# A change to a kernel

A Trainium2 kernel in raw Bass. Each change is traced through the code before it is run; then its result is given, and at the end why.

## The inputs

From the reference program:

~~~python
kernel_name = 'mk_macaron_d1_jaxref_r4_7e7b45'
_drawn_inputs = setup_inputs
def setup_inputs(seed: int=0):
    np.random.seed(seed)
    _w = jnp.asarray
    def _L0_attn_setup():
        import jax, jax.numpy as jnp
        import numpy as np
        DT = 0.01
        DAMP_MIN = 0.0005
        BATCH, SEQ, D_IN, N_STATE = (16, 512, 256, 128)
        key = jax.random.key(seed)
        k1, k2, k3, k4, k5 = jax.random.split(key, 5)
        u = jax.random.normal(k1, (BATCH, SEQ, D_IN), jnp.float32)
        A_real = jnp.minimum(jax.random.normal(k2, (N_STATE,), jnp.float32) * 0.1 - DAMP_MIN, -DAMP_MIN)
        A_imag = jax.random.normal(k3, (N_STATE,), jnp.float32)
        B = jax.random.normal(k4, (N_STATE, D_IN), jnp.float32) * 0.02
        C = jax.random.normal(k5, (D_IN, N_STATE), jnp.float32) * 0.02
        return {'u': u, 'A_real': A_real, 'A_imag': A_imag, 'B': B, 'C': C}
    _L0_attn_in = _L0_attn_setup()
    def _L0_ffn_setup():
        import jax, jax.numpy as jnp
        import numpy as np
        B, S, D, E, F = (2, 512, 256, 8, 1024)
        key = jax.random.key(seed)
        ks = jax.random.split(key, 4)
        return {'hidden_states': jax.random.normal(ks[0], (B, S, D), dtype=jnp.float32), 'Wr': jax.random.normal(ks[1], (D, E), dtype=jnp.float32) * (1.0 / np.sqrt(D)), 'W1': jax.random.normal(ks[2], (E, D, F), dtype=jnp.float32) * (1.0 / np.sqrt(D)), 'b1': jnp.zeros((E, F), dtype=jnp.float32), 'W2': jax.random.normal(ks[3], (E, F, D), dtype=jnp.float32) * (1.0 / np.sqrt(F)), 'b2': jnp.zeros((E, D), dtype=jnp.float32)}
    _L0_ffn_in = _L0_ffn_setup()
    _d = {'L0_attn_u': _L0_attn_in['u'], 'L0_attn_A_real': _L0_attn_in['A_real'], 'L0_attn_A_imag': _L0_attn_in['A_imag'], 'L0_attn_B': _L0_attn_in['B'], 'L0_attn_C': _L0_attn_in['C'], 'L0_ffn_Wr': _L0_ffn_in['Wr'], 'L0_ffn_W1': _L0_ffn_in['W1'], 'L0_ffn_b1': _L0_ffn_in['b1'], 'L0_ffn_W2': _L0_ffn_in['W2'], 'L0_ffn_b2': _L0_ffn_in['b2']}
    _x0 = _d['L0_attn_u']
    _d['L0_attn_u'] = jax.random.normal(jax.random.fold_in(jax.random.key(seed), 1), (1, 4096, 256), dtype=_x0.dtype)
    del _x0
    return _d
def setup_inputs(seed=0):
    import zlib
    import numpy as np
    out = dict(_drawn_inputs(seed))
    spreads = {'L0_ffn_b1': (0.0, 0.279), 'L0_ffn_b2': (0.0, 0.1)}
    factors = {}
    for name, (base, spread) in spreads.items():
        noise = np.random.default_rng([zlib.crc32(name.encode()), seed]).standard_normal(out[name].shape)
        drawn = base * np.exp(spread * noise) if base else spread * noise
        out[name] = jnp.asarray(drawn.astype(out[name].dtype))
    for name, factor in factors.items():
        out[name] = (out[name] * factor).astype(out[name].dtype)
    return out
~~~

## The kernel

This version passes the check below. Parts that the changes do not touch are left out, as marked.

~~~python
import math
from contextlib import ExitStack
import concourse.bass as bass
from concourse import mybir
F32 = mybir.dt.float32
F16 = mybir.dt.float16
BF16 = mybir.dt.bfloat16
I32 = mybir.dt.int32
U32 = mybir.dt.uint32
U8 = mybir.dt.uint8
ALU = mybir.AluOpType
ACT = mybir.ActivationFunctionType
AX = mybir.AxisListType.X
ABSMAX = bass.bass_isa.ReduceOp.absmax
P = 128
T = 4096
D = 256
DC = D // P
E = 8
F = 1024
FC = F // P
N = 128
NJ = T // P
CH = 512
CT = CH // P
NC = T // CH
NT = NJ + E - 1
NTE = NT + NT % 2
STEP = P // E
PAIRS = 2
RW = D + 2
NB = E + 1
GR = 8
RING = 6
EPS = 1e-5
DT = 0.01
BIG = 8192.0
SX = 2.0 ** 10
TOP = 2.0 ** 14
HB = float(D)
EXPONENT = 0x7F800000
TINY = 1e-30
WE = DC * F
WB = 2 * WE * 2
LAG = 4
NW = 2 * E
FIRST_LOW = NW - 3
COLUMNS = (NJ + 2, NT - 1)
class Chain:
    def __init__(self, engine, sem):
        self.engine, self.sem, self.n = engine, sem, 0
    def link(self, instruction):
        instruction.then_inc(self.sem, 1)
        self.n += 1
        self.engine.wait_ge(self.sem, self.n)
def macaron(nc, A):
    u, out = A["L0_attn_u"][0], A["out"][0]
    x1_dram = nc.dram_tensor("x_after_ffn1", [T, RW], F32, kind="Internal").ap()
    rec_dram = {ph: nc.dram_tensor(f"records_{ph}", [T, 4], F32, kind="Internal").ap() for ph in (1, 2)}
    x2_dram = nc.dram_tensor("x_after_ssm", [T, D], F32, kind="Internal").ap()
    ctx = ExitStack()
    with ctx:
        def sb(name, shape, dt=F32):
            return ctx.enter_context(nc.sbuf_tensor(name, shape, dt))
        def sem(name):
            return ctx.enter_context(nc.semaphore(name))
        ARENA = 15872
# ... lines 68 to 72 left out
        ident = sb("ident", [P, P])
        earlier = sb("earlier", [P, P], BF16)
# ... lines 75 to 85 left out
        b1t = sb("b1t", [P, E * FC])
# ... lines 87 to 89 left out
        rho = sb("rho", [P, 1])
        state = sb("state", [P, 2])
        wsum = sb("wsum", [P, NW])
        bound = sb("bound", [P, NW + E])
        wmag = bound[:, 0:NW]
        wscale = sb("wscale", [P, NW])
        gtop = sb("gtop", [P, 1])
        gall = sb("gall", [P, NW + E])
        xscale = sb("xscale", [P, E])
        hpow = sb("hpow", [P, E])
        hscale = sb("hscale", [P, E])
        inv1 = sb("inv1", [P, E])
        inv2 = sb("inv2", [P, E])
# ... lines 103 to 106 left out
        m2 = sb("m2", [P, NJ])
        sorti = sb("sorti", [P, NT, 3], I32)
        eid = sb("eid", [P, NT], I32)
        def view(at, *shape, dt=F32):
            size = 1
            for s in shape:
                size *= s
            words = size // 2 if dt in (F16, BF16) else size
            assert at + words <= ARENA
            a = big[:, 2 * E * WB + 4 * at:2 * E * WB + 4 * (at + words)].bitcast(dt)
            names = "abcd"[:len(shape)]
            if len(shape) == 1:
                return a
            return a.rearrange("p (" + " ".join(names) + ") -> p " + " ".join(names),
                               **{n: s for n, s in zip(names, shape)})
        xall = view(0, NC, CT, D)
        xt = [view(8192 + k * DC * CH, DC, CH) for k in range(2)]
# ... lines 124 to 127 left out
        gbc = view(12608, P)
        onesf = view(13120, P)
# ... lines 130 to 142 left out
        og = [view(6144 + k * RW, RW) for k in range(2)]
        xg = [view(8192 + k * D, D) for k in range(RING)]
        xng = [view(9728 + k * D, D) for k in range(2)]
        xts = [view(10240 + k * 256, 2, DC, P, dt=F16) for k in range(2)]
        outcols = [view(6912 + k * D, DC, P) for k in range(2)]
        xs = view(0, NJ, RW)
        uns = [view(NJ * RW + k * CT * D, CT, D) for k in range(2)]
# ... lines 150 to 158 left out
        recf = sb("recf", [P, RING, 4])
# ... lines 160 to 166 left out
        banks = ctx.enter_context(nc.psum_tensor("banks", [P, 8 * 512], F32))
        bank = [banks[:, 512 * k:512 * (k + 1)] for k in range(8)]
# ... lines 169 to 176 left out
        par_sb = sem("par_sb")
# ... lines 178 to 181 left out
        ext_t = sem("ext_t")
# ... lines 183 to 191 left out
        w_sum = sem("w_sum")
        w_sc = sem("w_sc")
        w_hi = sem("w_hi")
        w_lo = sem("w_lo")
        g_in = sem("g_in")
        owners = sem("owners")
        g_t = sem("g_t")
        g_max = sem("g_max")
        g_all = sem("g_all")
        inv_done = sem("inv_done")
        S = {}
        for ph in (1, 2):
            S[ph] = {k: sem(f"{k}_{ph}") for k in (
                "diff exps onehot counts slots vids rec_ready rec_stored vals row rowused sorted_sb sorted_all b2in xn turned "
                "xt_hi xt m1 gelu h_hi hsplit m2 o_chain o").split()}
            S[ph]["gath"] = [sem(f"gath{k}_{ph}") for k in range(RING)]
            S[ph]["scat"] = [sem(f"scat{k}_{ph}") for k in range(RING)]
        s_load = [sem(f"s_load{k}") for k in range(NC)]
# ... lines 210 to 221 left out
        def slot(q):
            return order[q]
        def width(q):
            return P if slot(q) < NJ else STEP * (NT - slot(q))
        def by_columns(q):
            return q >= 0 and COLUMNS[0] <= slot(q) < COLUMNS[1]
        def nth_by_columns(ph, q):
            return (ph - 1) * (COLUMNS[1] - COLUMNS[0]) + sum(by_columns(k) for k in range(q + 1))
        def in_slot(k):
            return len(range(k, NT, RING))
        def weight_parts(e, which):
            a = big[:, (2 * e + which) * WB:(2 * e + which + 1) * WB].bitcast(F16)
            if which == 0:
                a = a.rearrange("p (h w) -> p h w", h=2)
            else:
                a = a.rearrange("p (f h d) -> p h f d", f=FC, h=2)
            return a[:, 0], a[:, 1]
        def raw(e, which):
            a = big[:, (2 * e + which + LAG) * WB:(2 * e + which + LAG + 1) * WB].bitcast(F32)
            return a if which == 0 else a.rearrange("p (f d) -> p f d", f=FC)
        braw = view(14336, D)
        craw = view(14592, DC, N)
        b1raw = view(14848, P)[0:E * FC]
        araw = sb("araw", [P, 2])
        NPAR = 6
        BATCHES = ((0, 1), (1, 3), (3, 5), (5, NC))
        block = ctx.enter_context(nc.Block())
        @block.sync
        def _(sp):
            def load_x(c):
                sp.dma_start(xall[:, c], u_chunks[c]).then_inc(xload[c], 16)
# ... lines 253 to 258 left out
            def load_weights(n):
# ... lines 260 to 264 left out
                W = (W1, W2)[which]
# ... lines 266 to 284 left out
            def load_b2(ph):
                if ph == 1:
                    sp.wait_ge(S[ph]["sorted_sb"], 1)
                    sp.wait_ge(w_lo, FIRST_LOW + 2)
                else:
                    sp.wait_ge(s_stored[0], 16 * (NC // 2))
                    sp.wait_ge(s_sq, NC // 2)
                sp.dma_start(b2b, A["L0_ffn_b2"].rearrange("e d -> (e d)").partition_broadcast(P)) \
                    .then_inc(S[ph]["b2in"], 16)
            def store_records(ph):
                sp.wait_ge(S[ph]["rec_ready"], 1)
                sp.dma_start(rec_dram[ph].rearrange("(p j) k -> p j k", p=P), records[:]).then_inc(S[ph]["rec_stored"], 16)
            store_records(1)
            load_b2(1)
            for k in range(RING):
                sp.wait_ge(S[1]["scat"][k], 16 * in_slot(k))
            for c in range(NC):
                sp.dma_start(xs[:, c * CT:(c + 1) * CT, :], x1_chunks[c]).then_inc(s_load[c], 16)
            for c in range(NC):
                sp.wait_ge(s_x2, c + 1)
                sp.dma_start(x2_chunks[c], xs[:, c * CT:(c + 1) * CT, 0:D]).then_inc(s_stored[2 * c // NC], 16)
                if c == NC - 2:
                    load_b2(2)
            store_records(2)
            for k in range(RING):
                sp.wait_ge(S[2]["scat"][k], 16 * in_slot(k))
        @block.gpsimd
        def _(pool):
# ... lines 313 to 333 left out
            def ffn(ph, src, dst):
                s = S[ph]
                table = src
                pool.wait_ge(s["sorted_sb"], 1)
                if ph == 2:
                    for k in range(2):
                        pool.wait_ge(s_stored[k], 16 * (NC // 2))
                def fetch(q):
                    k = q % RING
                    if q >= RING:
                        pool.wait_ge(s["o"], q - RING + 1)
                    for to, source, index in ((xg[k], table, 0), (recf[:, k, :], rec_dram[ph], 1)):
                        if index == 1 and q == 0:
                            pool.wait_ge(s["sorted_all"], 1)
                            pool.wait_ge(s["rec_stored"], 16)
                        pool.indirect_dma_start(to, None, source, bass.IndirectOffsetOnAxis(
                            ap=sorti[:, slot(q), index:index + 1].bitcast(U32), axis=0)).then_inc(s["gath"][k], 16)
                def scatter(q):
                    pool.wait_ge(s["o"], q + 1)
                    pool.indirect_dma_start(dst, bass.IndirectOffsetOnAxis(ap=sorti[:, slot(q), 2:3].bitcast(U32), axis=0),
                                            og[q % 2] if ph == 1 else og[q % 2][:, 0:D], None, bounds_check=T - 1, oob_is_err=False) \
                        .then_inc(s["scat"][q % RING], 16)
                for q in range(RING):
                    fetch(q)
                for q in range(NT):
                    scatter(q)
                    if q + RING < NT:
                        fetch(q + RING)
# ... lines 362 to 373 left out
            def second_norm(of):
                chain.link(pool.tensor_scalar(m2[:, of], m2[:, of], 1.0 / D, EPS, ALU.mult, ALU.add))
                chain.link(pool.tensor_tensor(rstd[:, of], m2[:, of], mhalf[:, of], ALU.pow))
                pool.tensor_tensor(shift[:, of], nmean[:, of], rstd[:, of], ALU.mult).then_inc(s_nb2, 1)
# ... lines 378 to 402 left out
        def _(act):
# ... lines 404 to 410 left out
            def row_sums(e, which):
# ... lines 412 to 414 left out
                n = 2 * e + which
                if n:
                    act.wait_ge(w_sum, n)
                act.activation(to, src, ACT.Abs, accum_out=wsum[:, n:n + 1]).then_inc(w_sum, 1)
            def high_part(e, which):
                hi, lo = weight_parts(e, which)
                n = 2 * e + which
                act.wait_ge(w_sc, e + 1)
                if e >= 2:
                    act.wait_ge(w_lo, n - LAG + 1 if n + 1 < NW else FIRST_LOW + 1)
                act.activation(hi, raw(e, which), ACT.Copy, scale=wscale[:, n:n + 1]).then_inc(w_hi, 1)
            def odds(ph):
                act.wait_ge(S[ph]["diff"], 1)
                act.activation(rt[1], rt[0], ACT.Exp, bias=ln2[:, 0:1]).then_inc(S[ph]["exps"], 1)
# ... lines 429 to 468 left out
            def ffn(ph):
                s = S[ph]
                if ph == 2:
                    act.activation(spare[:], mhalf[:, 0:1], ACT.Gelu)
                def norm(q):
                    if q >= 2:
                        act.wait_ge(s["turned"], q - 1)
                    act.wait_ge(s["gath"][q % RING], q // RING * 32 + 32)
                    w = width(q)
                    act.activation(xng[q % 2][0:w], xg[q % RING][0:w], ACT.Identity, bias=recf[0:w, q % RING, 0:1],
                                   scale=recf[0:w, q % RING, 1:2]).then_inc(s["xn"], 1)
                experts = {}
                def high_x(q):
                    if q == 0:
                        act.wait_ge(owners, ph)
                        act.wait_ge(inv_done, 1)
                    e = experts[q] = act.value_load(eid[0:1, slot(q):slot(q) + 1], min_val=0, max_val=E - 1)
                    act.wait_ge(s["turned"], q + 1)
                    if q >= 2:
                        act.wait_ge(s["xt"], q - 1)
                        act.wait_ge(s["m1"], q * 2 - 2)
                    src = bank[6 + q % 2][:, 0:DC * P].rearrange("p (c t) -> p c t", c=DC)[:, :, 0:width(q)]
                    act.activation(xts[q % 2][:, 0, :, 0:width(q)], src, ACT.Copy, scale=xscale[:, bass.ds(e, 1)]).then_inc(s["xt_hi"], 1)
                def copy_columns(q):
                    w = width(q)
                    act.wait_ge(cols_done, nth_by_columns(ph, q))
                    src = bank[4 + q % 2][:, D:2 * D].rearrange("p (c t) -> p c t", c=DC)[:, :, 0:w]
                    act.copy(outcols[q % 2][:, :, 0:w], src).then_inc(cols_out, 1)
                norm(0)
                high_x(0)
                norm(1)
                if ph == 1:
                    act.activation(spare[:], mhalf[:, 0:1], ACT.Gelu)
                high_x(1)
                if ph == 1:
                    high_part(7, 1)
                norm(2)
                for q in range(NT):
                    e = experts[q]
                    for half in range(2):
                        act.wait_ge(s["m1"], q * 2 + half + 1)
                        if half == 0 and q >= 2:
                            act.wait_ge(s["hsplit"], q * 2 - 2)
                        for f in range(half * 4, half * 4 + 4):
                            src = bank[2 * (q % 2) + half][:, (f % 4) * P:(f % 4) * P + width(q)]
                            last = act.activation(hb[q % 2][:, f, 0:width(q)], src, ACT.Gelu,
                                                  bias=b1t[:, bass.ds(e * FC + f, 1)], scale=inv1[:, bass.ds(e, 1)])
                        last.then_inc(s["gelu"], 1)
                    if by_columns(q - 1):
                        copy_columns(q - 1)
                    if q + 2 < NT:
                        high_x(q + 2)
                    if q + 3 < NT:
                        norm(q + 3)
            ffn(1)
# ... lines 524 to 568 left out
        def _(dve):
# ... lines 570 to 598 left out
                last.then_inc(a_moments, 1)
            def weight_scales(e):
                two = slice(2 * e, 2 * e + 2)
                dve.wait_ge(w_sum, 2 * e + 2)
                link(dve.tensor_scalar(wsum[:, two], wsum[:, two], TINY, 1.0 / TOP, ALU.max, ALU.mult))
                link(dve.tensor_scalar(wmag[:, two].bitcast(I32), wsum[:, two].bitcast(I32), EXPONENT, None,
                                       ALU.bitwise_and))
                dve.reciprocal(wscale[:, two], wmag[:, two]).then_inc(w_sc, 1)
            def low_part(e, which):
                hi, lo = weight_parts(e, which)
                n = 2 * e + which
                dve.wait_ge(w_hi, n + 1)
                dve.scalar_tensor_tensor(lo, raw(e, which), wscale[:, n:n + 1], hi, ALU.mult, ALU.subtract) \
                    .then_inc(w_lo, 1)
            def parameters():
                dve.wait_ge(par_t, 1)
                for c in range(DC):
                    dve.scalar_tensor_tensor(wrc[:, c, 0:E], bank[5][:, E * FC:E * FC + E], -1.0 / D, wr[:, c, :], ALU.mult,
                                             ALU.add).then_inc(par_sb, 1)
                link(dve.tensor_copy(b1t[:], bank[5][:, 0:E * FC]))
                link(dve.tensor_reduce(bound[:, NW:NW + E], b1t[:].rearrange("p (e c) -> p e c", c=FC), AX, ALU.max,
                                       apply_absolute_value=True))
                dve.tensor_copy(bt[:], bank[4][:, 0:DC * N].rearrange("p (c n) -> p c n", c=DC))
                dve.tensor_copy(ct[:, 0:D], bank[4][:, DC * N:DC * N + D]).then_inc(par_sb, 1)
            def readout_of_x():
                dve.wait_ge(ext_t, 1)
                dve.tensor_copy(ct[:, D:D + NB], bank[7][:, 0:NB])
# ... lines 626 to 656 left out
                tmp = aa[:, part, :]
                link(dve.tensor_scalar(tmp, turn[:, col_b, :], col(15), None, ALU.mult))
                link(dve.scalar_tensor_tensor(back[:, part, :], turn[:, col_a, :], col(14), tmp, ALU.mult, how))
            def bounds_up():
                dve.wait_ge(g_t, 1)
                link(dve.tensor_reduce(gtop[0:NW + E, :], bank[7][0:NW + E, 0:P], AX, ALU.max))
                dve.tensor_scalar(gbc[0:NW + E, :], onesf[0:NW + E, :], gtop[0:NW + E, :], None, ALU.mult) \
                    .then_inc(g_max, 1)
            def product_scales():
                of = lambda t, k: t[:, 0:NW].rearrange("p (e k) -> p k e", k=2)[:, k, :]
                dve.wait_ge(g_all, 1)
                link(dve.tensor_copy(gall[:], bank[7][:, 256:256 + NW + E]))
                dve.tensor_scalar(inv1[:], of(gall, 0), 1.0 / SX, None, ALU.mult)
                link(dve.scalar_tensor_tensor(hpow[:], of(gall, 0), 2 * HB * TOP, gall[:, NW:NW + E], ALU.mult, ALU.add))
                link(dve.tensor_scalar(hpow[:].bitcast(I32), hpow[:].bitcast(I32), EXPONENT, None, ALU.bitwise_and))
                link(dve.scalar_tensor_tensor(inv2[:], of(gall, 1), 1.0 / TOP, hpow[:], ALU.mult, ALU.mult))
                link(dve.reciprocal(gall[:], gall[:]))
                link(dve.scalar_tensor_tensor(xscale[:], of(wmag, 0), SX, of(gall, 0), ALU.mult, ALU.mult))
                dve.scalar_tensor_tensor(hscale[:], of(wmag, 1), TOP, of(gall, 1), ALU.mult, ALU.mult)
                link(dve.reciprocal(hpow[:], hpow[:]))
                dve.tensor_tensor(hscale[:], hscale[:], hpow[:], ALU.mult).then_inc(inv_done, 1)
            je = lambda a: a.rearrange("p (j e) -> p j e", e=E)
            ej = lambda a: a.rearrange("p (e j) -> p e j", e=E)
            swap = lambda a: a.rearrange("p (e j) -> p j e", e=E)
# ... lines 681 to 765 left out
            def route_sorted(ph):
                s = S[ph]
                dve.wait_ge(s["rowused"], NJ // GR)
                number = bank[1][:, 0:NT]
                upper, empty, token, high = (view(12928 + NTE * k, NT) for k in range(4))
                dve.tensor_scalar(empty, number, 0.0, BIG, ALU.is_equal, ALU.mult)
                link(dve.tensor_scalar(upper, number, 0.0, None, ALU.is_gt))
                link(dve.tensor_tensor(token, number, upper, ALU.subtract))
                link(dve.scalar_tensor_tensor(token, token, float(T // 2), empty, ALU.add, ALU.add))
                dve.tensor_scalar(sorti[:, :, 0], token, float(T - 1), None, ALU.min).then_inc(s["sorted_sb"], 1)
                dve.wait_ge(s["sorted_sb"], 1)
                dve.tensor_scalar(sorti[:, :, 1], sorti[:, :, 0], P - 1, 5, ALU.bitwise_and, ALU.arith_shift_left)
                dve.tensor_copy(sorti[:, :, 2], token)
                link(dve.tensor_scalar(high.bitcast(I32), sorti[:, :, 0], 7, None, ALU.arith_shift_right))
                dve.tensor_tensor(sorti[:, :, 1], sorti[:, :, 1], high.bitcast(I32), ALU.add).then_inc(s["sorted_all"], 1)
            def ffn(ph):
# ... lines 782 to 784 left out
                def expert_of(q):
                    experts[q] = dve.value_load(eid[0:1, slot(q):slot(q) + 1], min_val=0, max_val=E - 1)
                def split_x(q):
                    w = width(q)
                    src = bank[6 + q % 2][:, 0:DC * P].rearrange("p (c t) -> p c t", c=DC)[:, :, 0:w]
                    sc = xscale[:, bass.ds(experts[q], 1)]
                    dve.wait_ge(s["xt_hi"], q + 1)
                    dve.scalar_tensor_tensor(xts[q % 2][:, 1, :, 0:w], src, sc, xts[q % 2][:, 0, :, 0:w], ALU.mult, ALU.subtract) \
                        .then_inc(s["xt"], 1)
                def split_h(q):
                    sc = hscale[:, bass.ds(experts[q], 1)]
                    if by_columns(q - 2):
                        dve.wait_ge(cols_done, nth_by_columns(ph, q - 2))
                    elif q >= 2:
                        dve.wait_ge(s["m2"], q - 1)
                    for half in range(2):
                        f = slice(4 * half, 4 * half + 4)
                        dve.wait_ge(s["gelu"], q * 2 + half + 1)
                        of = slice(0, width(q))
                        dve.tensor_scalar(hs[q % 2][:, 0, f, of], hb[q % 2][:, f, of], sc, None, ALU.mult) \
                            .then_inc(s["h_hi"], 1)
                        dve.wait_ge(s["h_hi"], q * 2 + half + 1)
                        dve.scalar_tensor_tensor(hs[q % 2][:, 1, f, of], hb[q % 2][:, f, of], sc,
                                                 hs[q % 2][:, 0, f, of], ALU.mult, ALU.subtract).then_inc(s["hsplit"], 1)
                def result(q):
                    e = experts[q]
                    if q == 0:
                        dve.wait_ge(s["b2in"], 16)
                    dve.wait_ge(s["m2"], q + 1)
                    if q >= 2:
                        dve.wait_ge(s["scat"][(q - 2) % RING], (q - 2) // RING * 16 + 16)
                    w = width(q)
                    o, acc = og[q % 2][0:w, 0:D], bank[4 + q % 2][0:w, 0:D]
                    i2 = inv2[0:w, bass.ds(e, 1)]
                    dve.scalar_tensor_tensor(o, acc, i2, b2b[0:w, bass.ds(e * D, D)], ALU.mult, ALU.add) \
                        .then_inc(s["o_chain"], 1)
                    dve.wait_ge(s["o_chain"], q + 1)
                    last = dve.scalar_tensor_tensor(o, o, recf[0:w, q % RING, 2:3], xg[q % RING][0:w], ALU.mult, ALU.add)
                    if ph == 1:
                        link(last)
                        link(dve.bn_stats(stats[0:w, q % 2, :], o))
                        last = dve.bn_aggr(og[q % 2][0:w, D:D + 2], stats[0:w, q % 2, :])
                    last.then_inc(s["o"], 1)
# ... lines 828 to 833 left out
                split_x(1)
                if ph == 1:
                    low_part(7, 1)
                split_h(0)
                for q in range(NT):
                    if q + 2 < NT:
                        split_x(q + 2)
                    if by_columns(q - 1):
                        result(q - 1)
                    if q + 1 < NT:
# ... lines 844 to 861 left out
            def scores_of_x():
                dve.wait_ge(a_lg, NC)
                link(dve.tensor_copy(logits[:], bank[6][:, 0:NJ * E].rearrange("p (j e) -> p j e", e=E)))
# ... lines 865 to 904 left out
            route_sorted(1)
            weight_scales(7)
            dve.wait_ge(w_sc, E)
            dve.sem_inc(g_in, 1)
            bounds_up()
            low_part(6, 0)
            product_scales()
            low_part(7, 0)
            ffn(1)
            both = lambda a: a.unsqueeze(1).to_broadcast([P, 2, CH])
# ... lines 915 to 976 left out
        def _(pe):
# ... lines 978 to 986 left out
            def turn_rows(src, to, done):
                for d in range(DC):
                    for i in range(CT):
                        last = pe.transpose(to[d][:, i * P:(i + 1) * P], src[:, i, d * P:(d + 1) * P], ident[:])
                last.then_inc(done, 1)
            def idle(times, to):
                for _ in range(times):
                    pe.matmul(to[:, 0:P], ident[:], iota_r[:], start=True, stop=True)
            def entry_turn(c):
                pe.wait_ge(xload[c], 16)
                if c >= 2:
                    pe.wait_ge(a_xt, c - 1)
                turn_rows(xall[:, c], bank[2 * (c % 2):2 * (c % 2) + 2], a_t)
            entry_turn(0)
            for c in range(NC):
                if c + 1 < NC:
                    entry_turn(c + 1)
                if c == 0:
                    pe.wait_ge(par_sb, DC)
                    for d in range(DC):
                        last = pe.matmul(bank[7][:, 0:NB], craw[:, d, :], wrc[:, d, :], start=(d == 0), stop=(d == DC - 1))
                    last.then_inc(ext_t, 1)
                pe.wait_ge(a_xt, c + 1)
                for i in range(CT):
                    at = (c * CT + i) * E
                    for d in range(DC):
                        last = pe.matmul(bank[6][:, at:at + E], xt[c % 2][:, d, i * P:(i + 1) * P], wrc[:, d, 0:E],
                                         start=(d == 0), stop=(d == DC - 1))
                last.then_inc(a_lg, 1)
            def largest_bounds():
                pe.wait_ge(g_in, 1)
                pe.transpose(bank[7][0:NW + E, 0:P], bound[:], ident[:]).then_inc(g_t, 1)
                pe.wait_ge(g_max, 1)
                pe.matmul(bank[7][:, 256:256 + NW + E], gbc[0:NW + E, :], ident[0:NW + E, 0:NW + E], start=True,
                          stop=True).then_inc(g_all, 1)
            def route(ph):
                s = S[ph]
                onehot = rt[3][:, 0:E * NJ // 2].bitcast(BF16)
                pe.wait_ge(s["onehot"], 1)
                if ph == 1:
                    pe.wait_ge(par_sb, 1 + DC)
                by_expert = onehot.rearrange("p (j e) -> p e j", e=E)
                counted = [bank[0][:, 256 * k:256 * k + 256].rearrange("p (e j) -> p e j", e=E) for k in range(2)]
                pe.matmul(counted[0], earlier[:], by_expert, start=True, stop=True)
                pe.matmul(counted[1], ones[:], by_expert, start=True, stop=True).then_inc(s["counts"], 1)
                if ph == 2:
                    idle(18, bank[2])
                pe.wait_ge(s["vals"], 1)
                for g in range(NJ // GR):
                    pe.wait_ge(s["row"], g + 1)
                    for j in range(GR * g, GR * g + GR):
                        last = pe.matmul(bank[1][:, 0:NTE], onerow[:, j, :], sval[:, j, :], start=(j == 0), stop=(j == NJ - 1))
                    last.then_inc(s["rowused"], 1)
                if ph == 2:
                    idle(12, bank[2])
            def ffn(ph):
                s = S[ph]
                def turn_tile(q):
                    pe.wait_ge(s["xn"], q + 1)
                    if q >= 2:
                        pe.wait_ge(s["xt"], q - 1)
                    w = width(q)
                    for d in range(DC):
                        last = pe.transpose(bank[6 + q % 2][:, d * P:d * P + w], xng[q % 2][0:w, d * P:(d + 1) * P],
                                            ident[0:w, 0:w])
                    last.then_inc(s["turned"], 1)
                def weights_of(q):
                    return pe.snap(pe.value_load(eid[0:1, slot(q):slot(q) + 1], min_val=0, max_val=E - 1) * (2 * WB))
                def product1(q, w, meanwhile=None):
                    pe.wait_ge(s["xt"], q + 1)
                    n_cols = width(q)
                    for half in range(2):
                        acc = bank[2 * (q % 2) + half]
                        if q >= 2:
                            pe.wait_ge(s["gelu"], q * 2 - 3 + half)
                        blocks = [[big[:, bass.ds(w + 2 * (wpart * WE + d * F + f * P), 2 * P)].bitcast(F16)
                                   for wpart in range(2) for d in range(DC)] for f in range(4 * half, 4 * half + 4)]
                        for block_of in blocks[0] + blocks[1] + blocks[2] + blocks[3]:
                            pe.lower_ap(block_of, for_matmul_weights=True)
                        for f, weights in enumerate(blocks):
                            n = 0
                            for wpart in range(2):
                                for d in range(DC):
                                    for xpart in range(2 - wpart):
                                        last = pe.matmul(acc[:, f * P:f * P + n_cols], weights[wpart * DC + d],
                                                         xts[q % 2][:, xpart, d, 0:n_cols], start=(n == 0), stop=(n == 5))
                                        n += 1
                        last.then_inc(s["m1"], 1)
                        if half == 0 and meanwhile is not None:
                            turn_tile(meanwhile)
                def product2(q, w):
                    of = slice(0, width(q))
                    acc = bank[4 + q % 2][of, 0:D]
                    if q >= 2:
                        pe.wait_ge(s["o_chain"], q - 1)
                    if q == 0 and ph == 1:
                        pe.wait_ge(w_lo, NW)
                    for half in range(2):
                        pe.wait_ge(s["hsplit"], q * 2 + half + 1)
                        fs = range(4 * half, 4 * half + 4)
                        parts = [[big[:, bass.ds(w + (WB + (2 * f + h) * 2 * D), 2 * D)].bitcast(F16) for h in range(2)] for f in fs]
                        for block_of in parts[0] + parts[1] + parts[2] + parts[3]:
                            pe.lower_ap(block_of)
                        for f, (high, low) in zip(fs, parts):
                            pe.matmul(acc, hs[q % 2][:, 0, f, of], high, start=(f == 0), stop=False)
                            pe.matmul(acc, hs[q % 2][:, 0, f, of], low, start=False, stop=False)
                            last = pe.matmul(acc, hs[q % 2][:, 1, f, of], high, start=False, stop=(f == FC - 1))
                    last.then_inc(s["m2"], 1)
# ... lines 1095 to 1124 left out
                for q in range(NT):
                    if q + 1 < NT:
                        w_next = weights_of(q + 1)
                    if q + 2 < NT:
                        turn_tile(q + 2)
                    if q + 1 < NT:
                        product1(q + 1, w_next)
                    if by_columns(q - 1):
# ... lines 1133 to 1136 left out
                        product2(q, w)
                    w = w_next
            route(1)
            largest_bounds()
            ffn(1)
            def turn_chunk(c):
                if c >= 1:
                    pe.wait_ge(s_uts, c)
                for i in range(CT):
                    pe.wait_ge(s_un, c * CT + i + 1)
                    for d in range(DC):
                        last = pe.transpose(bank[d][:, i * P:(i + 1) * P], uns[c % 2][:, i, d * P:(d + 1) * P], ident[:])
                    if c == 0 and i + 1 < CT:
                        idle(1, bank[2])
                last.then_inc(s_ut, 1)
                if c == 0:
                    idle(4, bank[2])
# ... lines 1154 to 1202 left out
INPUTS = ("L0_attn_u L0_attn_A_real L0_attn_A_imag L0_attn_B L0_attn_C L0_ffn_Wr L0_ffn_W1 L0_ffn_b1 L0_ffn_W2 "
          "L0_ffn_b2").split()
def kernel(**inputs):
# ... lines 1206 to 1210 left out
    aps = {name: nc.dram_tensor(name, a.shape, F32, kind="ExternalInput").ap() for name, a in arrays.items()}
    aps["out"] = nc.dram_tensor("out", (1, T, D), F32, kind="ExternalOutput").ap()
# ... lines 1213 to 1215 left out
~~~

## The check

Each version is built for the chip and then run in the instruction-level simulator with its race detector on. The run must end, and the outputs must be finite and agree with the reference within bounds. A version can fail by a data race, a semaphore race, a deadlock, NaN or inf, wrong values, a read of memory that it has not written, or a refusal by the build. The simulator fills memory that was never written with NaN and refuses most reads of bytes that still belong to an earlier tile. The race detector takes semaphore waits and drains, with what follows from them, as order. Queue order serves between TensorE's matmuls and transposes, except in the row-tile case below; on another engine it does not order a compute instruction's write after an earlier compute instruction's read, whatever the distance. It also counts as data races, when nothing orders them, two engines on one PSUM bank and 32-partition quadrant, reads included; two matmuls from different row tiles of one tiling mode into one bank and quadrant; and two Pool instructions in which different Q7 cores both read or both write the same 16 partitions, the cores being counted from each operand's start partition. A wait on an engine's compute instruction covers its earlier compute instructions. Most reads of SBUF or PSUM bytes last written under another tensor's name are refused, padding included.

## Change 1, to the kernel above

~~~diff
--- before.py
+++ after.py
@@ -35,11 +35,12 @@
 EPS = 1e-5
 DT = 0.01
 BIG = 8192.0
-SX = 2.0 ** 10
 TOP = 2.0 ** 14
-HB = float(D)
+ROOT = 2.0 ** 64
+SMALLEST = 2.0 ** -114
 EXPONENT = 0x7F800000
-TINY = 1e-30
+BY_PE = 2
+TURNS = 3
 WE = DC * F
 WB = 2 * WE * 2
 LAG = 4
@@ -90,12 +91,9 @@
         rho = sb("rho", [P, 1])
         state = sb("state", [P, 2])
         wsum = sb("wsum", [P, NW])
-        bound = sb("bound", [P, NW + E])
-        wmag = bound[:, 0:NW]
+        bound = sb("bound", [P, E])
+        wmag = sb("wmag", [P, NW])
         wscale = sb("wscale", [P, NW])
-        gtop = sb("gtop", [P, 1])
-        gall = sb("gall", [P, NW + E])
-        xscale = sb("xscale", [P, E])
         hpow = sb("hpow", [P, E])
         hscale = sb("hscale", [P, E])
         inv1 = sb("inv1", [P, E])
@@ -143,7 +141,8 @@
         og = [view(6144 + k * RW, RW) for k in range(2)]
         xg = [view(8192 + k * D, D) for k in range(RING)]
         xng = [view(9728 + k * D, D) for k in range(2)]
-        xts = [view(10240 + k * 256, 2, DC, P, dt=F16) for k in range(2)]
+        xts = [view(10240 + k * 256, 2, DC, P, dt=F16) for k in range(TURNS)]
+        xrows = [view(11008 + k * 256, 2, D, dt=F16) for k in range(2)]
         outcols = [view(6912 + k * D, DC, P) for k in range(2)]
         xs = view(0, NJ, RW)
         uns = [view(NJ * RW + k * CT * D, CT, D) for k in range(2)]
@@ -193,17 +192,15 @@
         w_sc = sem("w_sc")
         w_hi = sem("w_hi")
         w_lo = sem("w_lo")
-        g_in = sem("g_in")
+        w_all = sem("w_all")
         owners = sem("owners")
-        g_t = sem("g_t")
-        g_max = sem("g_max")
-        g_all = sem("g_all")
+        b1_sum = sem("b1_sum")
         inv_done = sem("inv_done")
         S = {}
         for ph in (1, 2):
             S[ph] = {k: sem(f"{k}_{ph}") for k in (
                 "diff exps onehot counts slots vids rec_ready rec_stored vals row rowused sorted_sb sorted_all b2in xn turned "
-                "xt_hi xt m1 gelu h_hi hsplit m2 o_chain o").split()}
+                "xt_hi xt xt_in m1 gelu h_hi hsplit m2 o_chain o").split()}
             S[ph]["gath"] = [sem(f"gath{k}_{ph}") for k in range(RING)]
             S[ph]["scat"] = [sem(f"scat{k}_{ph}") for k in range(RING)]
         s_load = [sem(f"s_load{k}") for k in range(NC)]
@@ -227,6 +224,8 @@
             return q >= 0 and COLUMNS[0] <= slot(q) < COLUMNS[1]
         def nth_by_columns(ph, q):
             return (ph - 1) * (COLUMNS[1] - COLUMNS[0]) + sum(by_columns(k) for k in range(q + 1))
+        def nth_turn(q):
+            return q - BY_PE + 1
         def in_slot(k):
             return len(range(k, NT, RING))
         def weight_parts(e, which):
@@ -239,6 +238,8 @@
         def raw(e, which):
             a = big[:, (2 * e + which + LAG) * WB:(2 * e + which + LAG + 1) * WB].bitcast(F32)
             return a if which == 0 else a.rearrange("p (f d) -> p f d", f=FC)
+        def sums(e):
+            return bank[7 if e % 2 == 0 else 5][:, 256:258]
         braw = view(14336, D)
         craw = view(14592, DC, N)
         b1raw = view(14848, P)[0:E * FC]
@@ -294,8 +295,21 @@
             def store_records(ph):
                 sp.wait_ge(S[ph]["rec_ready"], 1)
                 sp.dma_start(rec_dram[ph].rearrange("(p j) k -> p j k", p=P), records[:]).then_inc(S[ph]["rec_stored"], 16)
+            def turn_tiles(ph):
+                s = S[ph]
+                for q in range(BY_PE, NT):
+                    sp.wait_ge(s["xt"], q + 1)
+                    if q > BY_PE:
+                        sp.wait_ge(s["xt_in"], 16 * nth_turn(q - 1))
+                    if q >= TURNS:
+                        sp.wait_ge(s["m1"], 2 * (q - TURNS) + 2)
+                    w = width(q)
+                    sp.dma_start_transpose(xts[q % TURNS].rearrange("p h c t -> p (h c) t")[:, :, 0:w],
+                                           xrows[q % 2][0:w].rearrange("t h d -> t (h d)")) \
+                        .then_inc(s["xt_in"], 16)
             store_records(1)
             load_b2(1)
+            turn_tiles(1)
             for k in range(RING):
                 sp.wait_ge(S[1]["scat"][k], 16 * in_slot(k))
             for c in range(NC):
@@ -306,6 +320,7 @@
                 if c == NC - 2:
                     load_b2(2)
             store_records(2)
+            turn_tiles(2)
             for k in range(RING):
                 sp.wait_ge(S[2]["scat"][k], 16 * in_slot(k))
         @block.gpsimd
@@ -415,7 +430,7 @@
                 n = 2 * e + which
                 if n:
                     act.wait_ge(w_sum, n)
-                act.activation(to, src, ACT.Abs, accum_out=wsum[:, n:n + 1]).then_inc(w_sum, 1)
+                act.activation(to, src, ACT.Square, accum_out=wsum[:, n:n + 1]).then_inc(w_sum, 1)
             def high_part(e, which):
                 hi, lo = weight_parts(e, which)
                 n = 2 * e + which
@@ -472,23 +487,24 @@
                     act.activation(spare[:], mhalf[:, 0:1], ACT.Gelu)
                 def norm(q):
                     if q >= 2:
-                        act.wait_ge(s["turned"], q - 1)
+                        act.wait_ge(s["xt"], q - 1)
                     act.wait_ge(s["gath"][q % RING], q // RING * 32 + 32)
                     w = width(q)
-                    act.activation(xng[q % 2][0:w], xg[q % RING][0:w], ACT.Identity, bias=recf[0:w, q % RING, 0:1],
-                                   scale=recf[0:w, q % RING, 1:2]).then_inc(s["xn"], 1)
+                    shift_of, rstd_of = (recf[0:w, q % RING, k:k + 1] for k in range(2))
+                    act.activation(xng[q % 2][0:w], xg[q % RING][0:w], ACT.Identity, bias=shift_of, scale=rstd_of) \
+                        .then_inc(s["xn"], 1)
+                    if q >= BY_PE:
+                        if q - 2 >= BY_PE:
+                            act.wait_ge(s["xt_in"], 16 * nth_turn(q - 2))
+                        act.activation(xrows[q % 2][0:w, 0, :], xg[q % RING][0:w], ACT.Identity, bias=shift_of,
+                                       scale=rstd_of).then_inc(s["xt_hi"], 1)
                 experts = {}
+                def expert_of(q):
+                    experts[q] = act.value_load(eid[0:1, slot(q):slot(q) + 1], min_val=0, max_val=E - 1)
                 def high_x(q):
-                    if q == 0:
-                        act.wait_ge(owners, ph)
-                        act.wait_ge(inv_done, 1)
-                    e = experts[q] = act.value_load(eid[0:1, slot(q):slot(q) + 1], min_val=0, max_val=E - 1)
                     act.wait_ge(s["turned"], q + 1)
-                    if q >= 2:
-                        act.wait_ge(s["xt"], q - 1)
-                        act.wait_ge(s["m1"], q * 2 - 2)
                     src = bank[6 + q % 2][:, 0:DC * P].rearrange("p (c t) -> p c t", c=DC)[:, :, 0:width(q)]
-                    act.activation(xts[q % 2][:, 0, :, 0:width(q)], src, ACT.Copy, scale=xscale[:, bass.ds(e, 1)]).then_inc(s["xt_hi"], 1)
+                    act.copy(xts[q % TURNS][:, 0, :, 0:width(q)], src).then_inc(s["xt_hi"], 1)
                 def copy_columns(q):
                     w = width(q)
                     act.wait_ge(cols_done, nth_by_columns(ph, q))
@@ -503,6 +519,10 @@
                 if ph == 1:
                     high_part(7, 1)
                 norm(2)
+                act.wait_ge(owners, ph)
+                act.wait_ge(inv_done, 1)
+                for q in range(2):
+                    expert_of(q)
                 for q in range(NT):
                     e = experts[q]
                     for half in range(2):
@@ -517,7 +537,7 @@
                     if by_columns(q - 1):
                         copy_columns(q - 1)
                     if q + 2 < NT:
-                        high_x(q + 2)
+                        expert_of(q + 2)
                     if q + 3 < NT:
                         norm(q + 3)
             ffn(1)
@@ -599,10 +619,10 @@
                 last.then_inc(a_moments, 1)
             def weight_scales(e):
                 two = slice(2 * e, 2 * e + 2)
-                dve.wait_ge(w_sum, 2 * e + 2)
-                link(dve.tensor_scalar(wsum[:, two], wsum[:, two], TINY, 1.0 / TOP, ALU.max, ALU.mult))
-                link(dve.tensor_scalar(wmag[:, two].bitcast(I32), wsum[:, two].bitcast(I32), EXPONENT, None,
+                dve.wait_ge(w_all, e + 1)
+                link(dve.tensor_scalar(wmag[:, two].bitcast(I32), sums(e).bitcast(I32), 1, EXPONENT, ALU.arith_shift_right,
                                        ALU.bitwise_and))
+                link(dve.tensor_scalar(wmag[:, two], wmag[:, two], SMALLEST, ROOT / TOP, ALU.max, ALU.mult))
                 dve.reciprocal(wscale[:, two], wmag[:, two]).then_inc(w_sc, 1)
             def low_part(e, which):
                 hi, lo = weight_parts(e, which)
@@ -616,8 +636,8 @@
                     dve.scalar_tensor_tensor(wrc[:, c, 0:E], bank[5][:, E * FC:E * FC + E], -1.0 / D, wr[:, c, :], ALU.mult,
                                              ALU.add).then_inc(par_sb, 1)
                 link(dve.tensor_copy(b1t[:], bank[5][:, 0:E * FC]))
-                link(dve.tensor_reduce(bound[:, NW:NW + E], b1t[:].rearrange("p (e c) -> p e c", c=FC), AX, ALU.max,
-                                       apply_absolute_value=True))
+                dve.tensor_reduce(bound[:], b1t[:].rearrange("p (e c) -> p e c", c=FC), AX, ALU.max,
+                                  apply_absolute_value=True)
                 dve.tensor_copy(bt[:], bank[4][:, 0:DC * N].rearrange("p (c n) -> p c n", c=DC))
                 dve.tensor_copy(ct[:, 0:D], bank[4][:, DC * N:DC * N + D]).then_inc(par_sb, 1)
             def readout_of_x():
@@ -657,24 +677,15 @@
                 tmp = aa[:, part, :]
                 link(dve.tensor_scalar(tmp, turn[:, col_b, :], col(15), None, ALU.mult))
                 link(dve.scalar_tensor_tensor(back[:, part, :], turn[:, col_a, :], col(14), tmp, ALU.mult, how))
-            def bounds_up():
-                dve.wait_ge(g_t, 1)
-                link(dve.tensor_reduce(gtop[0:NW + E, :], bank[7][0:NW + E, 0:P], AX, ALU.max))
-                dve.tensor_scalar(gbc[0:NW + E, :], onesf[0:NW + E, :], gtop[0:NW + E, :], None, ALU.mult) \
-                    .then_inc(g_max, 1)
             def product_scales():
-                of = lambda t, k: t[:, 0:NW].rearrange("p (e k) -> p k e", k=2)[:, k, :]
-                dve.wait_ge(g_all, 1)
-                link(dve.tensor_copy(gall[:], bank[7][:, 256:256 + NW + E]))
-                dve.tensor_scalar(inv1[:], of(gall, 0), 1.0 / SX, None, ALU.mult)
-                link(dve.scalar_tensor_tensor(hpow[:], of(gall, 0), 2 * HB * TOP, gall[:, NW:NW + E], ALU.mult, ALU.add))
+                of = lambda k: wmag[:].rearrange("p (e k) -> p k e", k=2)[:, k, :]
+                dve.wait_ge(b1_sum, 1)
+                dve.tensor_copy(inv1[:], of(0))
+                link(dve.scalar_tensor_tensor(hpow[:], of(0), 2 * D ** 0.5 * TOP, bank[5][:, 128:128 + E], ALU.mult, ALU.add))
                 link(dve.tensor_scalar(hpow[:].bitcast(I32), hpow[:].bitcast(I32), EXPONENT, None, ALU.bitwise_and))
-                link(dve.scalar_tensor_tensor(inv2[:], of(gall, 1), 1.0 / TOP, hpow[:], ALU.mult, ALU.mult))
-                link(dve.reciprocal(gall[:], gall[:]))
-                link(dve.scalar_tensor_tensor(xscale[:], of(wmag, 0), SX, of(gall, 0), ALU.mult, ALU.mult))
-                dve.scalar_tensor_tensor(hscale[:], of(wmag, 1), TOP, of(gall, 1), ALU.mult, ALU.mult)
-                link(dve.reciprocal(hpow[:], hpow[:]))
-                dve.tensor_tensor(hscale[:], hscale[:], hpow[:], ALU.mult).then_inc(inv_done, 1)
+                link(dve.tensor_scalar(hpow[:], hpow[:], 1.0 / TOP, None, ALU.mult))
+                dve.tensor_tensor(inv2[:], of(1), hpow[:], ALU.mult)
+                dve.reciprocal(hscale[:], hpow[:]).then_inc(inv_done, 1)
             je = lambda a: a.rearrange("p (j e) -> p j e", e=E)
             ej = lambda a: a.rearrange("p (e j) -> p e j", e=E)
             swap = lambda a: a.rearrange("p (e j) -> p j e", e=E)
@@ -786,11 +797,14 @@
                     experts[q] = dve.value_load(eid[0:1, slot(q):slot(q) + 1], min_val=0, max_val=E - 1)
                 def split_x(q):
                     w = width(q)
-                    src = bank[6 + q % 2][:, 0:DC * P].rearrange("p (c t) -> p c t", c=DC)[:, :, 0:w]
-                    sc = xscale[:, bass.ds(experts[q], 1)]
                     dve.wait_ge(s["xt_hi"], q + 1)
-                    dve.scalar_tensor_tensor(xts[q % 2][:, 1, :, 0:w], src, sc, xts[q % 2][:, 0, :, 0:w], ALU.mult, ALU.subtract) \
-                        .then_inc(s["xt"], 1)
+                    if q < BY_PE:
+                        src = bank[6 + q % 2][:, 0:DC * P].rearrange("p (c t) -> p c t", c=DC)[:, :, 0:w]
+                        dve.tensor_tensor(xts[q % TURNS][:, 1, :, 0:w], src, xts[q % TURNS][:, 0, :, 0:w], ALU.subtract) \
+                            .then_inc(s["xt"], 1)
+                    else:
+                        dve.tensor_tensor(xrows[q % 2][0:w, 1, :], xng[q % 2][0:w], xrows[q % 2][0:w, 0, :], ALU.subtract) \
+                            .then_inc(s["xt"], 1)
                 def split_h(q):
                     sc = hscale[:, bass.ds(experts[q], 1)]
                     if by_columns(q - 2):
@@ -834,10 +848,11 @@
                 split_x(1)
                 if ph == 1:
                     low_part(7, 1)
+                split_x(2)
                 split_h(0)
                 for q in range(NT):
-                    if q + 2 < NT:
-                        split_x(q + 2)
+                    if q + 3 < NT:
+                        split_x(q + 3)
                     if by_columns(q - 1):
                         result(q - 1)
                     if q + 1 < NT:
@@ -905,10 +920,8 @@
             route_sorted(1)
             weight_scales(7)
             dve.wait_ge(w_sc, E)
-            dve.sem_inc(g_in, 1)
-            bounds_up()
+            product_scales()
             low_part(6, 0)
-            product_scales()
             low_part(7, 0)
             ffn(1)
             both = lambda a: a.unsqueeze(1).to_broadcast([P, 2, CH])
@@ -997,15 +1010,24 @@
                 if c >= 2:
                     pe.wait_ge(a_xt, c - 1)
                 turn_rows(xall[:, c], bank[2 * (c % 2):2 * (c % 2) + 2], a_t)
+            def sum_over_partitions(e):
+                pe.wait_ge(w_sum, 2 * e + 2)
+                if e >= 2:
+                    pe.wait_ge(w_sc, e - 1)
+                pe.matmul(sums(e), onesf, wsum[:, 2 * e:2 * e + 2], start=True, stop=True).then_inc(w_all, 1)
             entry_turn(0)
             for c in range(NC):
                 if c + 1 < NC:
                     entry_turn(c + 1)
+                if c == 4:
+                    sum_over_partitions(1)
                 if c == 0:
                     pe.wait_ge(par_sb, DC)
                     for d in range(DC):
                         last = pe.matmul(bank[7][:, 0:NB], craw[:, d, :], wrc[:, d, :], start=(d == 0), stop=(d == DC - 1))
                     last.then_inc(ext_t, 1)
+                    pe.wait_ge(par_sb, DC + 1)
+                    pe.matmul(bank[5][:, 128:128 + E], onesf, bound[:], start=True, stop=True).then_inc(b1_sum, 1)
                 pe.wait_ge(a_xt, c + 1)
                 for i in range(CT):
                     at = (c * CT + i) * E
@@ -1013,12 +1035,11 @@
                         last = pe.matmul(bank[6][:, at:at + E], xt[c % 2][:, d, i * P:(i + 1) * P], wrc[:, d, 0:E],
                                          start=(d == 0), stop=(d == DC - 1))
                 last.then_inc(a_lg, 1)
-            def largest_bounds():
-                pe.wait_ge(g_in, 1)
-                pe.transpose(bank[7][0:NW + E, 0:P], bound[:], ident[:]).then_inc(g_t, 1)
-                pe.wait_ge(g_max, 1)
-                pe.matmul(bank[7][:, 256:256 + NW + E], gbc[0:NW + E, :], ident[0:NW + E, 0:NW + E], start=True,
-                          stop=True).then_inc(g_all, 1)
+                if c == 1:
+                    sum_over_partitions(0)
+                if c == 5:
+                    sum_over_partitions(2)
+            sum_over_partitions(3)
             def route(ph):
                 s = S[ph]
                 onehot = rt[3][:, 0:E * NJ // 2].bitcast(BF16)
@@ -1031,6 +1052,9 @@
                 pe.matmul(counted[1], ones[:], by_expert, start=True, stop=True).then_inc(s["counts"], 1)
                 if ph == 2:
                     idle(18, bank[2])
+                else:
+                    for e in range(4, E - 1):
+                        sum_over_partitions(e)
                 pe.wait_ge(s["vals"], 1)
                 for g in range(NJ // GR):
                     pe.wait_ge(s["row"], g + 1)
@@ -1043,8 +1067,6 @@
                 s = S[ph]
                 def turn_tile(q):
                     pe.wait_ge(s["xn"], q + 1)
-                    if q >= 2:
-                        pe.wait_ge(s["xt"], q - 1)
                     w = width(q)
                     for d in range(DC):
                         last = pe.transpose(bank[6 + q % 2][:, d * P:d * P + w], xng[q % 2][0:w, d * P:(d + 1) * P],
@@ -1053,7 +1075,10 @@
                 def weights_of(q):
                     return pe.snap(pe.value_load(eid[0:1, slot(q):slot(q) + 1], min_val=0, max_val=E - 1) * (2 * WB))
                 def product1(q, w, meanwhile=None):
-                    pe.wait_ge(s["xt"], q + 1)
+                    if q < BY_PE:
+                        pe.wait_ge(s["xt"], q + 1)
+                    else:
+                        pe.wait_ge(s["xt_in"], 16 * nth_turn(q))
                     n_cols = width(q)
                     for half in range(2):
                         acc = bank[2 * (q % 2) + half]
@@ -1069,7 +1094,7 @@
                                 for d in range(DC):
                                     for xpart in range(2 - wpart):
                                         last = pe.matmul(acc[:, f * P:f * P + n_cols], weights[wpart * DC + d],
-                                                         xts[q % 2][:, xpart, d, 0:n_cols], start=(n == 0), stop=(n == 5))
+                                                         xts[q % TURNS][:, xpart, d, 0:n_cols], start=(n == 0), stop=(n == 5))
                                         n += 1
                         last.then_inc(s["m1"], 1)
                         if half == 0 and meanwhile is not None:
@@ -1125,8 +1150,6 @@
                 for q in range(NT):
                     if q + 1 < NT:
                         w_next = weights_of(q + 1)
-                    if q + 2 < NT:
-                        turn_tile(q + 2)
                     if q + 1 < NT:
                         product1(q + 1, w_next)
                     if by_columns(q - 1):
@@ -1137,7 +1160,7 @@
                         product2(q, w)
                     w = w_next
             route(1)
-            largest_bounds()
+            sum_over_partitions(E - 1)
             ffn(1)
             def turn_chunk(c):
                 if c >= 1:
~~~

### Trace

1. Hunks in order.
- Constants: SX, HB, TINY go; ROOT, SMALLEST, BY_PE=2, TURNS=3 come.
- `bound` becomes [P,E], `wmag` its own tensor; gtop, gall, xscale go.
- `xts`: three views at 10240+256k; `xrows`: two F16 views at 11008+256k.
- Semaphores w_all, b1_sum, xt_in added; g_in, g_t, g_max, g_all removed.
- `nth_turn(q)`=q-1; `sums(e)`: bank 7 (even e) or bank 5 (odd e), columns 256:258.
- SP: `turn_tiles` with `dma_start_transpose` from xrows to xts.
- ACT: Square in row_sums; norm waits xt and writes xrows; high_x becomes a copy for q=0,1; expert_of.
- DVE: weight_scales reads sums(e); the `bound` reduce loses its link; bounds_up goes; product_scales reads bank[5][:,128:136]; split_x branches and moves to q+3.
- PE: sum_over_partitions; a b1 matmul into bank 5; largest_bounds and the looped turn_tile go; product1 waits xt_in.

2. Space. xts ends at word 11008, xrows at 11520, below ARENA 15872. Whether 10752..11520 overlaps hb, hs or b2b lies in lines 130 to 142, which are left out.

3. Transpose counts. NT=39. For q=2 SP waits xt≥3, skips the xt_in and m1 waits, and brings xt_in to 16; product1(2) waits 16·nth_turn(2)=16. For q=3 SP waits xt≥4, xt_in≥16 and m1≥2, so product1(0) is finished with xts[0]. For q=38 it waits xt≥39, xt_in≥576, m1≥72; product1(38) waits 592. Can an early increment of the next DMA fill a count? The Trainium skill, DMA: Bandwidth & Descriptors, warns of this for two DMAs in flight on one semaphore. Transpose q+1 issues only after `sp.wait_ge(s["xt_in"], 16 * nth_turn(q - 1))` sees all of transpose q, so each multiple of 16 has one meaning. The operands are 2-byte, SBUF-destined, issued from SP, with widths 128 or 16·(39-slot), all multiples of 16.

4. Buffer reuse. xng[q%2]: norm(q) waits xt≥q-1, meaning split_x(q-2) is done. For q=2,3 split_x(0),(1) followed xt_hi, which followed `turned`, so the PE reads are covered too. xrows[q%2]: norm(4) waits xt_in≥16, the transpose of tile 2 that read xrows[0]. split_x(4) writes the low half after xt_hi≥5, which follows that wait. xt_hi order on ACT: high_x(0)=1, high_x(1)=2, norm(2)=3, then norm(q+3), matching `q + 1`. That increment also covers the earlier xng write on ACT.

5. Cycle test. ACT trip q: gelu(q) needs m1(q), then norm(q+3) needs split_x(q+1), transpose q+1 and gather q+3. DVE trip q: split_x(q+3) needs norm(q+3), which sits in ACT trip q. Transpose q+3 needs product1(q). product1(q+1) needs transpose q+1, which needs split_x(q+1) from DVE trip q-2 and product1(q-2). The wait hsplit≥2q-2 needs split_h(q-2), which is earlier. The gather ring is 6 deep: norm(q+3) needs `o`≥q-2, result(q-3), issued before DVE trip q. Every edge points backwards. SP's turn_tiles needs nothing that SP issues later.

6. Sum counts. PE issues e=0 (after c=1), 1 (c=4), 2 (after c=5), 3, then 4..6 inside route(1), then 7. w_all=e+1 matches `dve.wait_ge(w_all, e + 1)`. Reuse of sums(e) waits w_sc≥e-1, which is the reciprocal of e-2, after its read. Where ACT places row_sums and DVE places weight_scales(0..6) is left out, so a cycle through a_xt cannot be shown.

7. The b1 matmul and par_sb. `parameters` increments par_sb once for each c in range(DC), giving 1 and 2, and once on the last ct copy, giving 3. `pe.wait_ge(par_sb, DC + 1)` is 3, the ct copy, which covers the unlinked reduce into `bound` and the reads of banks 5 and 4. The passing route uses the same constant, `1 + DC`. The bound read is ordered.

8. Bank conflicts among the new sums. The Trainium skill, PSUM — Partial Sum Buffer, states that two engines on one bank and quadrant collide even at disjoint columns.
- Bank 5: weight_scales(1) follows w_all≥2, which is after the b1 matmul in PE order. product_scales follows w_sc≥8, after all sums.
- Bank 7, e=0: `readout_of_x` reads bank[7][:,0:NB] after ext_t. sums(0) is written after `pe.wait_ge(a_xt, 2)` and w_sum≥2. Whether these follow the readout depends on left-out lines. For e=2 the wait w_sc≥1 is a DVE instruction.
- Neighbouring e use different banks, so DVE reading sums(e-1) does not meet the write of sums(e).
- `start=True` groups are single matmuls and clear bits only, so bank[5][:,128:136] keeps its data.

9. Removed waits. largest_bounds had `pe.wait_ge(g_in, 1)` and g_max, which ordered PE's ffn(1) after weight_scales(7) and bounds_up on DVE. PE now goes from sum(7) into turn_tile(0) (bank 6) and turn_tile(1) (bank 7). The last DVE read of bank 7 is sums(6); sum(7) waits only w_sc≥6, which covers e=5. Does anything order turn_tile(1) after weight_scales(6)? turn_tile waits xn, norm waits the gather, Pool waits sorted_sb from route_sorted(1). `weight_scales(7)` is printed right after route_sorted(1), and w_sc counting needs weight_scales(6) earlier, so it precedes route_sorted or sits in the left-out lines before it. The chain holds. weight_scales(7) and product_scales read bank 5; product2(1) writes bank 5 after hsplit, later on DVE. product1(0) waits xt≥1 from split_x(0), after low_part(6,0) and low_part(7,0). high_x lost the inv_done wait but no longer reads a scale; gelu keeps it ahead of expert_of.

10. product_scales on DVE. inv1 copy reads wmag after w_sc≥E. hpow passes through three links. inv2 and the reciprocal only read hpow, and inv_done covers both. split_h reads hscale after gelu, which follows inv_done on ACT. result reads inv2 after m2, further down the same chain.

11. Overlap with raw weights. View words start beyond 2·E·WB bytes, and raw(7,·) with LAG=4 lies in that arena. raw(7,1) starts at 19·WB, which is arena byte 3·8192, word 6144, and ends at word 8192. So xts and xrows at 10240 and above are clear of it.

12. Numbers. For W1, the sum of squares is about 256·1024/256=1024, biased exponent 137. Shifting right by 1 and masking gives exponent field 68, which is 2^-59; times 2^64/2^14 gives 2^-9. Scaled weights are 512·w, at most about 150, inside F16. W2 sum is about 256 (just under or over): field 67, 2^-10, so the scale is 1024 and the values are similar. hpow: 2^-9·32·2^14=1024, plus a b1 sum near 128·0.5, masks to 1024; divided by TOP it is 1/16, so hscale=16 and h·16 stays small. x is unscaled, high plus low in F16. inv1=wmag1 and inv2=wmag2·hpow undo the scales exactly. The shift-and-mask is an int32 op with PSUM input only, writing SBUF. All scales are equal across partitions through `onesf`; its dtype F32 matches wsum, and its placement at word 13120 lies above route_sorted's views (12928+160).

13. Forecast. No printed line yields a certain fault. The riskiest new access is the SBUF-to-SBUF transpose into xts[q%3], closed by `sp.wait_ge(s["m1"], 2 * (q - TURNS) + 2)` and the serial xt_in wait. Open possibilities rest on unseen lines: sums(0) against the bank 7 readout, onesf being alive through route(1), view overlap, and the build accepting the transpose pattern. A pass is expected, with a data race as the next likeliest outcome.

Verdict before the run: it passes the check (chance of passing: 57 in 100).

### Result

The version failed with a data race.

~~~text
PsumBankConflict: PSUM bank conflict (core 0): PE WRITE(banks) and the earlier DVE READ(banks) both use PSUM bank 7, partitions 0-31, and nothing orders them: the earlier instruction is DVE instruction #66 and engine PE is only synchronized with DVE instructions through #23.
Prior Instruction I-7795 : DVE TensorCopy wait:S[ext_t]>=1 out=[dt.float32@ct_set+256:[[265, 128], [1, 9]]] in=[dt.float32@banks_set+3584:[[4096, 128], [1, 9]]] 
Current Instruction I-11593 :  PE Matmult wait:S[w_sum]>=2 out=[dt.float32@banks_set+3840:[[4096, 128], [1, 2]]] in=[dt.float32@wsum_set:[[16, 128], [1, 2]], dt.float32@weights_arena_set+45888:[[48640, 128], [1, 128]]] start_tensor_calc=True stop_tensor_calc=True tile_size=(128, 128) tile_position=(0, 0)  update:S[w_all]++1
~~~

## Trying a fix

Step 8 left this pair open: DVE #66, the `ext_t` copy of `bank[7][:, 0:NB]`, against sums(0) behind `w_sum` 2 in bank 7. PE is synchronized with DVE only through #23. The repair tried here counts that copy and makes sums(0) wait; later even sums follow `w_sc`.

~~~diff
--- before.py
+++ after.py
@@ -643,5 +643,5 @@
             def readout_of_x():
                 dve.wait_ge(ext_t, 1)
-                dve.tensor_copy(ct[:, D:D + NB], bank[7][:, 0:NB])
+                dve.tensor_copy(ct[:, D:D + NB], bank[7][:, 0:NB]).then_inc(par_sb, 1)
             col = lambda k: ev[:, k:k + 1]
             def rotation():
@@ -1037,4 +1037,5 @@
                 last.then_inc(a_lg, 1)
                 if c == 1:
+                    pe.wait_ge(par_sb, DC + 2)
                     sum_over_partitions(0)
                 if c == 5:
~~~

The fourth `par_sb` increment comes from the copy itself, so `DC + 2` orders PE behind its bank 7 read. Earlier counts stay valid because this increment follows theirs on DVE. The copy already ran before the reported matmul, so the wait should not deadlock. Remaining risks are conflicts hidden behind this first one, in the later sums, the arena overlap or the DMA transpose. A pass is more likely than not. Chance of passing: 70 in 100.

The patched version passed the check.

The run confirms that the patched version passes the check; it was not run on a chip. The patch cures the fault. The increment on the readout copy and `pe.wait_ge(par_sb, DC + 2)` supply an order that was missing, and the sums of even `e` stay in bank 7. The calls of `parameters` and `readout_of_x` lie in left-out lines. That the copy's increment is the fourth follows from the printed bodies, as long as no left-out line also increments `par_sb`: the copy waits for `ext_t`, which PE raises only after the first `DC` increments of `parameters`. What it gives up is PE's freedom to run ahead of that copy. No other printed place needs the same wait.

## Why change 1 failed

The Trainium skill, PSUM — Partial Sum Buffer, gives the deciding rule: two engines on one bank and quadrant need an order, even at disjoint columns. Before the change, PE's next printed write to bank 7 was in `largest_bounds`, behind DVE's later `g_in`. By that page, a chip would raise `PSUM_COLLISION` and could read wrong `ct` values if the accesses overlapped in time; whether they do was not run.

The trace in hindsight. Step 8 found the exact pair and left it open: "Whether these follow the readout depends on left-out lines." The producer of `a_xt` is indeed not printed. Step 13 listed the pair among its open possibilities, but named the transpose as riskiest and concluded "A pass is expected".

The printed code pointed the other way:
- `if e >= 2` skips the only DVE wait in `sum_over_partitions` for e=0.
- `w_sum` is incremented on ScalarE.
- The printed readout copy carries no increment.
- The diff adds no wait for the readout.

Step 9 checked the removed `g_in` wait only against `ffn(1)`. It missed that this wait had also kept PE's next printed write to bank 7 behind the readout.

The counts in steps 3, 11 and 12 recount correctly. The other open points (`onesf`, view overlap, the transpose pattern) are unchanged in the patched version, which passed.

To carry over. When a change adds or moves an access to a PSUM bank, list each access of another engine to the same bank and 32-partition quadrant, read or write and at any columns. Name the wait, the drain or the chain of them that orders the two, including on first trips where a guard such as `if e >= 2` skips a wait. A pair with no order that can be named counts against a pass.
